# A change to a kernel

A Trainium2 kernel in raw Bass for eight cores. Each change is traced through the code before it is run; then its result is given, and at the end why.

## The inputs

From the reference program:

~~~python
kernel_name = 'mk_seq_postln_d1_jaxref_2048_4446af'
def setup_inputs(seed: int = 0):
    np.random.seed(seed)
    _w = jnp.asarray
    def _L0_attn_setup():
        import jax, jax.numpy as jnp
        import numpy as np
        import math
        NUM_HEADS = 16
        BASE = 10000.0
        def _rope_tables(T, head_size, dtype):
            half = head_size // 2
            thetas = BASE ** (-jnp.arange(half, dtype=jnp.float32) / half)
            ang = jnp.arange(T, dtype=jnp.float32)[:, None] * thetas[None, :]
            return (jnp.sin(ang).astype(dtype), jnp.cos(ang).astype(dtype))
        def _apply_rope(x, sin, cos):
            x1 = x[..., 0::2]
            x2 = x[..., 1::2]
            r1 = x1 * cos - x2 * sin
            r2 = x1 * sin + x2 * cos
            return jnp.stack([r1, r2], axis=-1).reshape(x.shape)
        key = jax.random.key(seed)
        ks = jax.random.split(key, 5)
        B, T, C = (4, 2048, 2048)
        return {'x': jax.random.normal(ks[0], (B, T, C), dtype=jnp.float32), 'w_qkv': jax.random.normal(ks[1], (3 * C, C), dtype=jnp.float32) * (1.0 / math.sqrt(C)), 'b_qkv': jax.random.normal(ks[2], (3 * C,), dtype=jnp.float32) * 0.02, 'w_out': jax.random.normal(ks[3], (C, C), dtype=jnp.float32) * (1.0 / math.sqrt(C)), 'b_out': jax.random.normal(ks[4], (C,), dtype=jnp.float32) * 0.02}
    _L0_attn_in = _L0_attn_setup()
    def _L0_ffn_setup():
        import jax, jax.numpy as jnp
        import numpy as np
        ZERO_POINT = 128.0
        def _dequant(wq, scale):
            return (wq.astype(jnp.float32) - ZERO_POINT) * scale[:, None]
        key = jax.random.key(seed)
        ks = jax.random.split(key, 7)
        H, I = (2048, 8192)
        B, S = (2, 2048)
        hidden_state = jax.random.normal(ks[0], (B, S, H), dtype=jnp.float32)
        gate_w = jax.random.randint(ks[1], (I, H), 0, 256, dtype=jnp.int32)
        up_w = jax.random.randint(ks[2], (I, H), 0, 256, dtype=jnp.int32)
        down_w = jax.random.randint(ks[3], (H, I), 0, 256, dtype=jnp.int32)
        gate_scale = jax.random.uniform(ks[4], (I,), dtype=jnp.float32) * 0.02
        up_scale = jax.random.uniform(ks[5], (I,), dtype=jnp.float32) * 0.02
        down_scale = jax.random.uniform(ks[6], (H,), dtype=jnp.float32) * 0.02
        return {'hidden_state': hidden_state, 'gate_w': gate_w, 'gate_scale': gate_scale, 'up_w': up_w, 'up_scale': up_scale, 'down_w': down_w, 'down_scale': down_scale}
    _L0_ffn_in = _L0_ffn_setup()
    _d = {
        "L0_attn_x": _L0_attn_in["x"],
        "L0_attn_w_qkv": _L0_attn_in["w_qkv"],
        "L0_attn_b_qkv": _L0_attn_in["b_qkv"],
        "L0_attn_w_out": _L0_attn_in["w_out"],
        "L0_attn_b_out": _L0_attn_in["b_out"],
        "L0_ffn_gate_w": _L0_ffn_in["gate_w"],
        "L0_ffn_gate_scale": _L0_ffn_in["gate_scale"],
        "L0_ffn_up_w": _L0_ffn_in["up_w"],
        "L0_ffn_up_scale": _L0_ffn_in["up_scale"],
        "L0_ffn_down_w": _L0_ffn_in["down_w"],
        "L0_ffn_down_scale": _L0_ffn_in["down_scale"],
    }
    _x0 = _d["L0_attn_x"]
    _d["L0_attn_x"] = jax.random.normal(jax.random.fold_in(jax.random.key(seed), 1), (4, 4096, 2048), dtype=_x0.dtype)
    del _x0
    return _d
~~~

## The kernel

This version passes the check below. Parts that the changes do not touch are left out, as marked.

~~~python
import math
import numpy as np
import ml_dtypes
from contextlib import ExitStack
import concourse.bass as bass
import concourse.mybir as mybir
from concourse.bass_utils import run_bass_kernel_spmd
F32 = mybir.dt.float32
BF16 = mybir.dt.bfloat16
I32 = mybir.dt.int32
AF = mybir.ActivationFunctionType
ALU = mybir.AluOpType
AXX = mybir.AxisListType.X
B, T, C, H, D, DH = 4, 4096, 2048, 16, 128, 64
II = 8192
NCORE = 8
NTOK = 2048
NSLOT = 16
# ... lines 19 to 24 stand in the diff
    xP = dt("xP", [2, 4, 128, 16 * 512], F32, kind="ExternalInput").ap()
    xown = dt("xown", [NTOK, C], F32, kind="ExternalInput").ap()
# ... lines 27 to 30 left out
    bq_r = dt("bq_r", [128, H], F32, kind="ExternalInput").ap()
    bk_r = dt("bk_r", [128, H], F32, kind="ExternalInput").ap()
# ... lines 33 to 40 left out
    cos_in = dt("cos_in", [128, T], F32, kind="ExternalInput").ap()
    sin_in = dt("sin_in", [128, T], F32, kind="ExternalInput").ap()
# ... lines 43 to 45 left out
    k_sp = dt("k_sp", [8, 2, 128, T], BF16, kind="Internal").ap()
    q_sp = dt("q_sp", [8, 2, 128, NTOK], BF16, kind="Internal").ap()
    v_sp = dt("v_sp", [H, 128, 32, 128], BF16, kind="Internal").ap()
    hcD = dt("hcD", [7, 2, 128, 32, 512], BF16, kind="Internal").ap()
    dcD = dt("dcD", [2, 7, 128, 32, 512], BF16, kind="Internal").ap()
# ... lines 51 to 54 left out
    def sem(name):
        return EO(nc.semaphore(name))
    def sb(es, name, shape, dtype):
        return es.enter_context(nc.sbuf_tensor(name, shape, dtype))
# ... lines 59 to 67 left out
    eps_sb = sb(eso, "eps_sb", [128, 1], F32)
# ... lines 69 to 71 left out
    with nc.Block() as block:
# ... lines 73 to 77 left out
        def const_sp(E):
            for dst, src in ((bqr_sb, bq_r), (bkr_sb, bk_r), (gsc_sb, gsc_in),
                             (usc_sb, usc_in)):
                E.dma_start(out=dst[:], in_=src).then_inc(c_sp, 16)
            E.wait_ge(c_sp, 64)
        def const_dve(E):
            E.memset(allones[:], 1.0)
            E.memset(eps_sb[:], EPS).then_inc(c_dve, 1)
            E.wait_ge(c_dve, 1)
# ... lines 87 to 112 stand in the diff
            jobs = [(m, 'k', m, 0, sub) for sub in range(2) for m in range(4)]
            load0, last_job = [], []
            for m, (kind, i, half) in enumerate(strips):
                nsub, nslot = (4, 2) if kind == 'v' else (2, 1)
                if m >= 4:
                    jobs += [(m, kind, i, half, sub) for sub in range(nsub)]
                load0.append(len(last_job))
                last = max(n for n in range(len(jobs)) if jobs[n][0] == m)
                last_job += [last] * nslot
            NL = len(last_job)
            own_rope = len([j for j in jobs if j[1] != 'v' and j[3] == 0])
            ropes = [sum(1 for j in jobs[:n] if j[1] != 'v') for n in range(len(jobs) + 1)]
            vals = [sum(1 for j in jobs[:n] if j[1] == 'v') for n in range(len(jobs) + 1)]
            def pool(E):
                def wload(l):
                    m = max(k for k in range(len(strips)) if load0[k] <= l)
                    kind, i, half = strips[m]
                    src = {'k': wkP, 'q': wqP, 'v': wvP}[kind]
                    r = i * 2 + l - load0[m] if kind == 'v' else i
                    if l >= 4:
                        E.wait_ge(proj, 2 * (last_job[l - 4] + 1))
                    E.dma_start(out=wr[l % 4][:], in_=src[r]).then_inc(w_in[l % 4], 16)
                def xload(half, g):
                    E.dma_start(out=xr[half][:, g].rearrange("p k c -> p (k c)"),
                                in_=xP[half, g]).then_inc(x_in[half][g], 16)
                wload(0)
                xload(0, 0)
                xload(0, 1)
                wload(1)
                wload(2)
                wload(3)
                xload(0, 2)
                xload(0, 3)
                for g in range(4):
                    xload(1, g)
                for l in range(4, NL):
                    wload(l)
            def sp(E):
# ... lines 151 to 160 stand in the diff
                    if kind == 'v' and sub == 0:
                        if nv >= 2:
                            E.wait_ge(vadd, 4 * (vals[n] - 4))
                        E.dma_start(out=bvs[nv % 2][:], in_=bv_bc_in[:, i * 512:(i + 1) * 512]
                                    ).then_inc(bv_in[nv % 2], 16)
# ... lines 166 to 171 stand in the diff
                        E.wait_ge(rope, 2 * ropes[n + 1])
                    t0 = half * 2048 + sub * 1024
                    if kind == 'v':
# ... lines 175 to 189 stand in the diff
                    if n >= 2 and jobs[n - 2][1] == 'v':
# ... lines 191 to 194 left out
                    if sub == 0:
# ... lines 196 to 208 left out
                    else:
                        w = wr[l % 4][:].rearrange("p (k s c) -> p k s c", k=16, s=2)
                        for side in range(2):
                            for g in range(2):
                                if m in (0, 19):
                                    E.wait_ge(x_in[half][sub * 2 + g], 16)
                                for k in range(16):
                                    q = side * 2 + g
                                    mm = E.matmul(p[:, q * 512:(q + 1) * 512],
                                                  w[:, k, side, :],
                                                  xr[half][:, sub * 2 + g, k, :],
                                                  start=(k == 0), stop=(k == 15))
                            mm.then_inc(proj, 1)
# ... lines 222 to 234 stand in the diff
                            E.tensor_tensor(
# ... lines 236 to 239 left out
                                ALU.add).then_inc(vadd, 1)
# ... lines 241 to 248 stand in the diff
                        E.wait_ge(proj, 2 * n + 1)
                        E.scalar_tensor_tensor(rt[0][:], p[:, 0:1024], b_sb[:, 2 * i:2 * i + 1],
                                               cosT[:, cs], ALU.add, ALU.mult).then_inc(mul, 1)
                        E.scalar_tensor_tensor(rt[1][:], p[:, 0:1024], b_sb[:, 2 * i:2 * i + 1],
                                               sinT[:, cs], ALU.add, ALU.mult).then_inc(mul, 1)
                        E.wait_ge(proj, 2 * n + 2)
                        E.scalar_tensor_tensor(rt[2][:], p[:, 1024:2048],
                                               b_sb[:, 2 * i + 1:2 * i + 2],
                                               sinT[:, cs], ALU.add, ALU.mult).then_inc(mul, 1)
                        E.scalar_tensor_tensor(rt[3][:], p[:, 1024:2048],
# ... lines 259 to 266 stand in the diff
                        E.wait_ge(mul, 4 * nr)
                        E.tensor_tensor(o[:, 1024:2048], rt[1][:], rt[3][:], ALU.add
                                        ).then_inc(rope, 1)
            with nc.Block() as block:
                block.gpsimd(pool)
                block.sync(sp)
                block.tensor(tensor)
                block.vector(vector)
# ... lines 275 to 280 stand in the diff
        nA11, A22, A12, nA21 = w[:, 0], w[:, 1], wraw[:, 1], wraw[:, 2]
        if n < 4:
# ... lines 283 to 286 left out
            dst, src, sg = ((nA11, wraw[:, 0], -1.0), (A22, wraw[:, 3], 1.0),
                            (A12, A12, 1.0), (nA21, nA21, -1.0))[n]
            E.tensor_scalar(dst, src, sg, -128.0 * sg, ALU.mult, ALU.add).then_inc(wprep, 1)
        else:
            if n == 4:
                E.wait_ge(wprep, 9 * q + 4)
            slot, a, c = ((2, A12, nA11), (3, A22, nA21), (4, nA11, A22),
                          (5, nA21, nA11), (6, A12, A22))[n - 4]
            E.tensor_tensor(w[:, slot], a, c, ALU.subtract).then_inc(wprep, 1)
# ... lines 296 to 299 left out
    wo_in = [sem(f"wo_in{i}") for i in range(4)]
# ... lines 301 to 309 stand in the diff
            rc = [sb(es, f"rc{i}", [128, 512], F32) for i in range(2)]
# ... lines 311 to 314 left out
            vf = [woT[:, 12 + i, :] for i in range(2)]
# ... lines 316 to 322 stand in the diff
            vf_out = [sem(f"vf_out{i}") for i in range(2)]
# ... lines 324 to 333 left out
            steps = [(h, band, jp) for h in range(H) for band in range(4)
                     for jp in range(4 + 4 * band)]
            NP, PER = len(steps), 40
            c0s = [max(0, jp - 4 * band) * 128 for h, band, jp in steps]
# ... lines 338 to 344 stand in the diff
            fill = [max(0, min(NF, NF * (cols[P + 1] - cols[FILL0]) // (cols[FILL1] - cols[FILL0])))
# ... lines 346 to 349 left out
            for P in range(NP + SLAG + 1):
# ... lines 351 to 353 left out
                if P >= SLAG and P - SLAG < NP and final[P - SLAG]:
# ... lines 355 to 357 left out
            def pool(E):
                def xload(j):
                    if j >= 2:
                        E.wait_ge(fproj, 4 * (j - 1))
                    E.dma_start(out=xf[j % 2].rearrange("p k c -> p (k c)"),
                                in_=xP[j // 4, j % 4]).then_inc(xf_in[j % 2], 16)
                E.wait_ge(wsum, 8)
                for i in range(2):
                    E.dma_start(out=wf[:, 8 * i:8 * i + 8].rearrange("p k c -> p (k c)"),
                                in_=wvP[6 + i]).then_inc(wf_in, 16)
                xload(0)
                xload(1)
                for j in range(8):
                    E.wait_ge(fadd, 4 * (j + 1))
                    b0 = 4 * j
                    E.dma_start(out=v_sp[12:16, :, b0:b0 + 4, :].rearrange(
                                    "h p b d -> p h (b d)"),
                                in_=vf[j % 2].rearrange("p (h c) -> p h c", h=4)
                                ).then_inc(vf_out[j % 2], 16)
                    if j + 2 < 8:
                        xload(j + 2)
                for i in range(2):
                    E.wait_ge(vf_out[i], 16 * 4)
                for i in range(4):
                    E.dma_start(out=woT[:, 4 * i:4 * i + 4, :].rearrange("p d c -> p (d c)"),
                                in_=woP[i]).then_inc(wo_in[i], 16)
# ... lines 384 to 405 stand in the diff
                def slot_free(e):
# ... lines 407 to 410 left out
                def scores(P):
                    h, band, jp = steps[P]
                    hb, c0, e = h % 2, c0s[P], step_slot[P]
                    if band == 0 and jp == 0:
                        E.wait_ge(kqv_in[hb], 80 * (h // 2 + 1))
                    slot_free(e)
                    for u in range(2):
                        kcol = u * 2048 + jp * 128
                        mm = E.matmul(sps[e % 2][:, u * 512 + c0:u * 512 + 512],
                                      Kh[hb][:, kcol:kcol + 128],
# ... lines 421 to 423 left out
                def weigh(P):
                    h, band, jp = steps[P]
                    hb, B, c0 = h % 2, band_of(P), c0s[P]
# ... lines 427 to 437 left out
                def sums(P):
                    B = band_of(P)
# ... lines 440 to 472 left out
            def scalar(E):
                scale = 1.0 / math.sqrt(D)
                for P in range(NP + SLAG + 1):
                    if P < NP:
                        c0, e = c0s[P], step_slot[P]
                        if P >= RING:
                            E.wait_ge(wsum, P - RING + 1)
                            E.wait_ge(accd, P - RING + 1)
# ... lines 481 to 485 left out
                    if P >= SLAG and P - SLAG < NP and final[P - SLAG]:
                        B = band_of(P - SLAG)
# ... lines 488 to 497 left out
            def vector(E):
# ... lines 499 to 510 left out
                for P in range(NP + NLAG + 1):
                    if P < NP:
# ... lines 513 to 519 left out
                        if jp == 0:
                            if B >= 2:
                                E.wait_ge(score, sum_slot[B - 2] + 1)
                            E.tensor_copy(acc[B % 2][:], pt[P % RING][:]).then_inc(accd, 1)
# ... lines 524 to 528 left out
                    if P >= NLAG and P - NLAG < NP and final[P - NLAG]:
                        h, band, jp = steps[P - NLAG]
                        B = band_of(P - NLAG)
                        E.wait_ge(recip, B + 1)
                        E.wait_ge(wsum, P - NLAG + 1)
# ... lines 534 to 546 left out
    def phase_outproj():
        es = ExitStack()
        with es:
# ... lines 550 to 554 left out
            mv2 = sb(es, "mv2", [128, 4], F32)
            sd1 = sb(es, "sd1", [128, 2], F32)
            rstd = sb(es, "rstd", [128, 2], F32)
            nmr = sb(es, "nmr", [128, 2], F32)
# ... lines 559 to 566 left out
            aggr = sem("aggr_o")
            sdev = sem("sdev_o")
            rcp = sem("rcp_o")
            shift = sem("shift_o")
            norm = sem("norm_o")
# ... lines 572 to 574 left out
            def sp(E):
                E.dma_start(out=bo_bc[:], in_=bo_bc_in).then_inc(b_in, 16)
                for tb in range(16):
                    if tb >= 2:
                        E.wait_ge(radd, 2 * (tb - 1))
                    E.dma_start(out=xot[tb % 2][:], in_=xown[tb * 128:(tb + 1) * 128, :]
                                ).then_inc(x_in[tb % 2], 16)
                    if tb:
                        E.wait_ge(norm, tb)
                        E.dma_start(out=y1tm_sp[tb - 1], in_=y1nst[(tb - 1) % 2][:]
                                    ).then_inc(y1_out[(tb - 1) % 2], 16)
                E.wait_ge(norm, 16)
                E.dma_start(out=y1tm_sp[15], in_=y1nst[1][:]).then_inc(y1_out[1], 16)
                E.wait_ge(y1_out[0], 128)
                E.wait_ge(y1_out[1], 128)
            def tensor(E):
                def transposes(tb):
                    E.wait_ge(norm, tb + 1)
# ... lines 593 to 616 left out
            def vector(E):
                E.wait_ge(b_in, 16)
                for tb in range(16):
                    tp = tb % 2
                    for fh in range(2):
# ... lines 622 to 624 left out
                        if tb >= 2:
                            E.wait_ge(norm, tb - 1)
# ... lines 627 to 637 left out
                    E.bn_aggr(mv2[:, tp * 2:tp * 2 + 2], bn6[:, tp * 24:(tp + 1) * 24]
                              ).then_inc(aggr, 1)
                    E.wait_ge(sdev, tb + 1)
                    E.reciprocal(rstd[:, tp:tp + 1], sd1[:, tp:tp + 1]).then_inc(rcp, 1)
                    E.wait_ge(rcp, tb + 1)
# ... lines 643 to 648 left out
            def scalar(E):
                def evacuate(tb):
                    for fg in range(2):
                        E.wait_ge(tposed, 2 * tb + fg + 1)
                        E.activation(avy[:, 8 * fg:8 * fg + 8, tb * 128:(tb + 1) * 128],
                                     ttp[fg][:].rearrange("p (a b) -> p a b", a=8),
                                     AF.Identity).then_inc(tev, 1)
                for tb in range(16):
                    tp = tb % 2
                    E.wait_ge(aggr, tb + 1)
                    E.activation(sd1[:, tp:tp + 1], mv2[:, tp * 2 + 1:tp * 2 + 2], AF.Sqrt,
                                 bias=eps_sb[:]).then_inc(sdev, 1)
# ... lines 661 to 664 left out
                    E.activation(y1nst[tp][:], y1f[tp][:], AF.Identity,
                                 bias=nmr[:, tp:tp + 1], scale=rstd[:, tp:tp + 1]
                                 ).then_inc(norm, 1)
                    evacuate(tb)
            def pool(E):
                E.dma_start(out=wraw[:].rearrange("p a k c -> p (a k c)"), in_=gwP[0]
                            ).then_inc(w_in_gu, 16)
                E.wait_ge(w_in_gu, 16)
# ... lines 673 to 684 left out
    def phase_gateup():
        es = ExitStack()
        with es:
# ... lines 688 to 708 left out
            prod_mm = sem("prod_mm")
# ... lines 710 to 716 left out
            hd_out = [sem(f"hd_out{i}") for i in range(2)]
            hs_out = sem("hs_out")
            dr_out = [sem(f"dr_out{i}") for i in range(2)]
            ds_out = sem("ds_out")
# ... lines 721 to 730 left out
            def pool(E):
                def wload(q):
                    if q:
                        E.wait_ge(wprep, 9 * q)
                    src = gwP if q % 2 == 0 else uwP
                    E.dma_start(out=wraw[:].rearrange("p a k c -> p (a k c)"),
                                in_=src[q // 2]).then_inc(w_in_gu, 16)
                def dload(d):
                    if d == 0:
                        E.wait_ge(ysm, 5)
                    elif d >= 2:
                        E.wait_ge(dprep, 5 * (d - 1))
                        E.wait_ge(dr_out[d % 2], 16 * (d // 2))
                    E.dma_start(out=draw[d % 2], in_=dwP[d].rearrange(
                        "p (k c) -> p k c", k=4)).then_inc(d_in[d % 2], 16)
                wload(1)
                dload(0)
                dload(1)
                for q in range(64):
                    if q + 2 < 64:
# ... lines 751 to 756 stand in the diff
                    if s == 0:
                        E.wait_ge(wprep, 9 * (q + 1))
                    for x, i in enumerate(PROD):
# ... lines 760 to 778 left out
                        mm.then_inc(prod_mm, 1)
            def scalar(E):
                def finish(G, n, quad, tile, ready):
                    j, s, row = G // 4, G % 2, quad // 2
                    E.wait_ge(ev_dve, 5 * G + ready)
                    if is_up(G):
# ... lines 785 to 789 left out
                        E.activation(us[:, quad, :], tile[:], AF.Identity,
                                     scale=usc_sb[:, j + 32 * row:j + 32 * row + 1]
                                     ).then_inc(act, 1)
                    else:
# ... lines 794 to 797 left out
                        E.activation(gs[:, s * 4 + quad, :], tile[:], AF.Silu,
                                     scale=gsc_sb[:, j + 32 * row:j + 32 * row + 1]
                                     ).then_inc(act, 1)
                for G in range(129):
                    b = G % 2
                    if G < 128:
# ... lines 804 to 806 left out
                        E.wait_ge(prod_mm, 7 * G + 1)
                        E.activation(c12[b][:], pm[b][0][:], AF.Identity
                                     ).then_inc(ev_act, 1)
                        E.wait_ge(prod_mm, 7 * G + 2)
# ... lines 811 to 818 left out
                    E.wait_ge(prod_mm, 7 * G + 5)
                    E.activation(c11[b][:], pm[b][0][:], AF.Identity).then_inc(ev_act, 1)
                    finish(G, 3, 3, c22[b], 4)
            def vector(E):
# ... lines 823 to 828 left out
                def dstep(d, n):
# ... lines 830 to 833 left out
                    else:
                        if n == 1:
                            E.wait_ge(dcen, d + 1)
                            if d:
                                E.wait_ge(ds_out, 16 * d)
# ... lines 839 to 843 left out
                def hidden(G, n):
                    u, s = up_no(G), G % 2
                    quad = (2, 1, 3, 0)[n - 1]
                    dst = {2: hx[1], 1: hx[0], 3: hd[s][:, 1], 0: hd[s][:, 0]}[quad]
# ... lines 848 to 850 left out
                    if n == 3 and u >= 2:
                        E.wait_ge(hd_out[s], 16 * (u // 2))
# ... lines 853 to 864 left out
                def comb(G, n):
                    b = G % 2
                    pa, pb, pc, pd = pm[b][2], pm[b][0], pm[b][3], pm[b][1]
                    if n == 1:
                        E.wait_ge(prod_mm, 7 * G + 3)
# ... lines 870 to 872 left out
                    elif n == 2:
                        E.wait_ge(prod_mm, 7 * G + 4)
# ... lines 875 to 877 left out
                    elif n == 3:
                        E.wait_ge(prod_mm, 7 * G + 6)
# ... lines 880 to 889 left out
                    else:
                        E.wait_ge(prod_mm, 7 * G + 7)
# ... lines 892 to 955 left out
            def sp(E):
                for G in range(129):
                    if G and is_up(G - 1):
                        u, j, s = up_no(G - 1), (G - 1) // 4, (G - 1) % 2
                        E.wait_ge(hid, 4 * u + 4)
                        E.dma_start(out=hcD[0:2, s, :, j, :].rearrange("i p c -> p i c"),
                                    in_=hd[s]).then_inc(hd_out[s], 16)
                        E.wait_ge(hsum, 5 * (u + 1))
                        E.dma_start(out=hcD[2:7, s, :, j, :].rearrange("i p c -> p i c"),
                                    in_=hs).then_inc(hs_out, 16)
                    if G < 128 and G % 2 == (1 if is_up(G) else 0):
                        d = G // 2
                        cs, kb = d // 32, d % 32
                        E.wait_ge(dprep, 5 * (d + 1))
                        E.dma_start(out=dcD[cs, 0:5, :, kb, :].rearrange("i p c -> p i c"),
                                    in_=dsum).then_inc(ds_out, 16)
                        E.dma_start(out=dcD[cs, 5:7, :, kb, :].rearrange("i p c -> p i c"),
                                    in_=draw[d % 2][:, 0::3]).then_inc(dr_out[d % 2], 16)
                for i in range(2):
                    E.wait_ge(hd_out[i], 16 * 32)
                    E.wait_ge(dr_out[i], 16 * 32)
                E.wait_ge(hs_out, 16 * 64)
                E.wait_ge(ds_out, 16 * 64)
            with nc.Block() as block:
                block.gpsimd(pool)
                block.sync(sp)
                block.tensor(tensor)
                block.vector(vector)
                block.scalar(scalar)
    phase_gateup()
    y1_es.close()
    HSLOT = {3: 0, 4: 1, 1: 2, 2: 3, 5: 4, 6: 5, 7: 6}
    DSLOT = {1: 0, 3: 1, 4: 2, 6: 3, 7: 4, 2: 5, 5: 6}
    DORD = (3, 5, 1, 2, 4, 6, 7)
    def phase_down():
        es = ExitStack()
        with es:
            wd = [sb(es, f"wd{i}", [128, 32, 512], BF16) for i in range(2)]
            hb = [sb(es, f"hb{i}", [128, 32, 512], BF16) for i in range(2)]
            o11 = sb(es, "o11", [128, 8, 512], F32)
# ... lines 996 to 1010 stand in the diff
            wd_in = [sem(f"wd_in{i}") for i in range(2)]
# ... lines 1012 to 1019 left out
            aggr = sem("aggr_d")
            sdev = sem("sdev_d")
            rcp = sem("rcp_d")
            shift = sem("shift_d")
# ... lines 1024 to 1030 stand in the diff
                    for x, i in enumerate(DORD):
                        for s in range(2):
# ... lines 1033 to 1039 left out
            def fin_tile(cs, i, s, b):
                half = 1 if i in (4, 6) else 0
                ch = cs * 2 + (1 if i in (5, 6) else 0)
                return s * 8 + half * 4 + b, ch
            def row_of(r):
                return ((r % 8) // 4) * 8 + (4 if r < 8 else 0) + r % 4
            def row_count(r):
                return 16 * (r // 2 + 1) if r < 8 else 64 + 32 * ((r - 8) // 2 + 1)
            def dve_done(n):
# ... lines 1049 to 1055 stand in the diff
                        E.wait_ge(tile_mm, 8 * (u - 1))
                    for k in range(0, 32, 8):
                        E.dma_start(out=wd[u % 2][:, k:k + 8, :],
                                    in_=dcD[cs, DSLOT[DORD[x]], :, k:k + 8, :]
                                    ).then_inc(wd_in[u % 2], 16)
                def hload(v):
                    x, s = (v // 2) % 7, v % 2
                    if v >= 2:
                        E.wait_ge(tile_mm, 4 * (v - 1))
                    for k in range(0, 32, 8):
# ... lines 1066 to 1071 stand in the diff
                        E.dma_start(out=y2row[r % 2][:, ca:cb], in_=y2_sp[tb][:, ca:cb]
                                    ).then_inc(y2_in[r % 2], 16)
                def rload(f):
                    cs, r = f // 32, f % 32
                    i, s, b = (5, 4, 6, 7)[r // 8], (r % 8) // 4, r % 4
                    tb, ch = fin_tile(cs, i, s, b)
                    if f >= 2:
# ... lines 1079 to 1092 stand in the diff
                for n, cs, x, i, s, b in tiles():
                    if final(i):
# ... lines 1095 to 1107 left out
                        if f >= 48:
                            r = f - 48
# ... lines 1110 to 1138 stand in the diff
                    if n < 4:
# ... lines 1140 to 1145 left out
                    if n >= 8:
                        if ((n - 8) // 8) % 7 == 0:
                            E.wait_ge(ev_act, ((n - 8) // 56) * 8 + (n - 8) % 8 + 1)
                        else:
                            E.wait_ge(ev_dve, dve_done(n - 8))
                    for k in range(32):
                        mm = E.matmul(pm[n % 8][:], hb[v % 2][:, k, b * 128:(b + 1) * 128],
                                      wd[u % 2][:, k, :], start=(k == 0), stop=(k == 31))
                    mm.then_inc(tile_mm, 1)
            def scalar(E):
                for n, cs, x, i, s, b in tiles():
                    t = s * 4 + b
                    if i == 3:
# ... lines 1159 to 1161 left out
                        E.activation(oxx[:, t, :], pm[n % 8][:], AF.Identity)
                        E.activation(o22[:, t, :], pm[n % 8][:], AF.Identity
                                     ).then_inc(ev_act, 1)
# ... lines 1165 to 1180 stand in the diff
                    t = s * 4 + b
                    p = pm[n % 8][:]
                    q11, q22, qxx = o11[:, t, :], o22[:, t, :], oxx[:, t, :]
# ... lines 1184 to 1220 left out
                    if f >= 48:
                        r = f - 48
                        if r >= 2:
                            E.wait_ge(norm, 2 * (r - 1))
                        yb = y2row[r % 2][:, ch * 512:(ch + 1) * 512]
# ... lines 1226 to 1231 left out
                    E.bn_stats(bnacc[:, tb * 24 + ch * 6:tb * 24 + ch * 6 + 6], yb
                               ).then_inc(stat, 1)
# ... lines 1234 to 1248 stand in the diff
                block.scalar(scalar)
# ... lines 1250 to 1254 left out
def _host_tables(par):
# ... lines 1256 to 1262 left out
    cos, sin = np.cos(ang).astype(np.float32).T, np.sin(ang).astype(np.float32).T
    cosT = np.ascontiguousarray(np.concatenate([cos, cos], axis=0))
    sinT = np.ascontiguousarray(np.concatenate([sin, sin], axis=0))
# ... lines 1266 to 1270 left out
def kernel(L0_attn_x, L0_attn_w_qkv, L0_attn_b_qkv, L0_attn_w_out, L0_attn_b_out,
# ... lines 1272 to 1317 left out
    for c in range(NCORE):
        b, par = c // 2, c % 2
        cosT, sinT, mask, rows, order = tabs[par]
# ... lines 1321 to 1338 left out
~~~

## The check

Each version is built for the chip and then run in the instruction-level simulator with its race detector on. The run must end, and the outputs must be finite and agree with the reference within bounds. A version can fail by a data race, a semaphore race, a deadlock, NaN or inf, wrong values, a read of memory that it has not written, or a refusal by the build. The simulator fills memory that was never written with NaN and refuses most reads of bytes that still belong to an earlier tile.

## Change 1, to the kernel above

~~~diff
--- before.py
+++ after.py
@@ -19,6 +19,7 @@
 NEG = -1.0e9
 EPS = 1.0e-5
 WTOP = 198 * 1024
+KTOP = 185984
 def build_program():
     nc = bass.Bass("TRN2", target_bir_lowering=False)
     dt = nc.dram_tensor
@@ -87,26 +88,43 @@
         block.gpsimd(const_pool)
         block.sync(const_sp)
         block.vector(const_dve)
+    Kh = [nc.alloc_sbuf_tensor_at(f"Kh{i}", [128, T], BF16, offset=KTOP + i * 8192)
+          for i in range(2)]
+    Vh = [nc.alloc_sbuf_tensor_at(f"Vh{i}", [128, 32, 128], BF16, offset=KTOP + (2 + i) * 8192)
+          for i in range(2)]
+    Qh = [nc.alloc_sbuf_tensor_at(f"Qh{i}", [128, NTOK], BF16,
+                                  offset=KTOP + 4 * 8192 + i * 4096) for i in range(2)]
+    kqv_in = [sem(f"kqv_in{i}") for i in range(2)]
+    def load_kq(E, h):
+        hb, i, r = h % 2, h // 2, (h % 2) * 64
+        for u in range(2):
+            E.dma_start(out=Kh[hb][u * 64:(u + 1) * 64, :],
+                        in_=k_sp[i, u, r:r + 64, :]).then_inc(kqv_in[hb], 16)
+            E.dma_start(out=Qh[hb][u * 64:(u + 1) * 64, :],
+                        in_=q_sp[i, u, r:r + 64, :]).then_inc(kqv_in[hb], 16)
+    def load_v(E, h):
+        E.dma_start(out=Vh[h % 2][:], in_=v_sp[h]).then_inc(kqv_in[h % 2], 16)
     def phase_qkv():
         es = ExitStack()
         with es:
-            xr = [sb(es, f"xr{i}", [128, 4, 16, 512], BF16) for i in range(2)]
+            xr1 = sb(es, "xr1", [128, 4, 16, 512], BF16)
             cosT = sb(es, "cosT", [128, 2048], F32)
             sinT = sb(es, "sinT", [128, 2048], F32)
             wr = [sb(es, f"wr{i}", [128, 4096], BF16) for i in range(4)]
             rt = [sb(es, f"rt{i}", [128, 1024], BF16) for i in range(4)]
-            ost = [sb(es, f"ost{i}", [128, 2048], BF16) for i in range(2)]
+            ost = [sb(es, f"ost{i}", [128, 2048], BF16) for i in range(4)]
             bvs = [sb(es, f"bvs{i}", [128, 512], F32) for i in range(2)]
+            xr = [sb(es, "xr0", [128, 4, 16, 512], BF16), xr1]
             pj = [ps(es, f"pj{i}", [128, 2048], F32) for i in range(2)]
             x_in = [[sem(f"x_in{h}{g}") for g in range(4)] for h in range(2)]
             w_in = [sem(f"w_in{i}") for i in range(4)]
-            tab_in = sem("tab_in")
+            tab_in = [sem(f"tab_in{i}") for i in range(2)]
             bv_in = [sem(f"bv_in{i}") for i in range(2)]
             proj = sem("proj")
             mul = sem("mul")
             rope = sem("rope")
             vadd = sem("vadd")
-            st_out = [sem(f"st_out{i}") for i in range(2)]
+            st_out = [sem(f"st_out{i}") for i in range(4)]
             strips = [(kind, i, half) for half, kind, cnt in
                       ((0, 'k', 8), (0, 'q', 8), (0, 'v', 3), (1, 'k', 8), (1, 'v', 3))
                       for i in range(cnt)]
@@ -151,10 +169,11 @@
                 def tabs(half):
                     if half:
                         E.wait_ge(rope, 2 * own_rope)
-                    E.dma_start(out=cosT[:], in_=cos_in[:, half * 2048:(half + 1) * 2048]
-                                ).then_inc(tab_in, 16)
-                    E.dma_start(out=sinT[:], in_=sin_in[:, half * 2048:(half + 1) * 2048]
-                                ).then_inc(tab_in, 16)
+                    for c in range(2):
+                        t0 = half * 2048 + c * 1024
+                        for dst, src in ((cosT, cos_in), (sinT, sin_in)):
+                            E.dma_start(out=dst[:, c * 1024:(c + 1) * 1024],
+                                        in_=src[:, t0:t0 + 1024]).then_inc(tab_in[c], 16)
                 nv = 0
                 tabs(0)
                 for n, (m, kind, i, half, sub) in enumerate(jobs):
@@ -166,6 +185,11 @@
                         nv += 1
                     if kind == 'v' and half == 0 and i == 0 and sub == 1:
                         tabs(1)
+                    if n == len(jobs) - 4:
+                        for c in range(4):
+                            E.wait_ge(st_out[c], 16 * (n // 4))
+                        load_kq(E, 0)
+                        load_v(E, 0)
                     if kind == 'v':
                         E.wait_ge(vadd, 4 * vals[n + 1])
                     else:
@@ -175,15 +199,15 @@
                         b0 = half * 16 + sub * 4
                         E.dma_start(out=v_sp[4 * i:4 * i + 4, :, b0:b0 + 4, :].rearrange(
                                         "h p b d -> p h (b d)"),
-                                    in_=ost[n % 2][:].rearrange("p (h c) -> p h c", h=4)
-                                    ).then_inc(st_out[n % 2], 16)
+                                    in_=ost[n % 4][:].rearrange("p (h c) -> p h c", h=4)
+                                    ).then_inc(st_out[n % 4], 16)
                     else:
                         dst = k_sp if kind == 'k' else q_sp
                         E.dma_start(out=dst[i, :, :, t0:t0 + 1024].rearrange("r p t -> p r t"),
-                                    in_=ost[n % 2][:].rearrange("p (r t) -> p r t", r=2)
-                                    ).then_inc(st_out[n % 2], 16)
-                for i in range(2):
-                    E.wait_ge(st_out[i], 16 * (len(jobs) // 2))
+                                    in_=ost[n % 4][:].rearrange("p (r t) -> p r t", r=2)
+                                    ).then_inc(st_out[n % 4], 16)
+                for i in range(4):
+                    E.wait_ge(st_out[i], 16 * (len(jobs) // 4))
             def tensor(E):
                 for n, (m, kind, i, half, sub) in enumerate(jobs):
                     p = pj[n % 2]
@@ -222,13 +246,13 @@
             def vector(E):
                 nr = nv = 0
                 for n, (m, kind, i, half, sub) in enumerate(jobs):
-                    p, o = pj[n % 2], ost[n % 2]
+                    p, o = pj[n % 2], ost[n % 4]
                     if kind == 'v':
                         if sub == 0:
                             E.wait_ge(bv_in[nv % 2], 16 * (nv // 2 + 1))
                             nv += 1
-                        if n >= 2:
-                            E.wait_ge(st_out[n % 2], 16 * (n // 2))
+                        if n >= 4:
+                            E.wait_ge(st_out[n % 4], 16 * (n // 4))
                         ov = o[:].rearrange("p (h b d) -> p b h d", h=4, b=4)
                         for blk in range(4):
                             E.wait_ge(proj, 2 * n + 1 + blk // 2)
@@ -241,8 +265,8 @@
                     else:
                         b_sb = bkr_sb if kind == 'k' else bqr_sb
                         cs = slice(sub * 1024, (sub + 1) * 1024)
-                        if nr in (0, own_rope):
-                            E.wait_ge(tab_in, 32 if nr == 0 else 64)
+                        if (nr < own_rope) == (half == 0) and m in (0, 19):
+                            E.wait_ge(tab_in[sub], 32 * (half + 1))
                         if nr:
                             E.wait_ge(rope, 2 * nr)
                         nr += 1
@@ -259,8 +283,8 @@
                                                b_sb[:, 2 * i + 1:2 * i + 2],
                                                cosT[:, cs], ALU.add, ALU.mult
                                                ).then_inc(mul, 1)
-                        if n >= 2:
-                            E.wait_ge(st_out[n % 2], 16 * (n // 2))
+                        if n >= 4:
+                            E.wait_ge(st_out[n % 4], 16 * (n // 4))
                         E.wait_ge(mul, 4 * nr - 1)
                         E.tensor_tensor(o[:, 0:1024], rt[0][:], rt[2][:], ALU.subtract
                                         ).then_inc(rope, 1)
@@ -275,6 +299,9 @@
     phase_qkv()
     wraw = nc.alloc_sbuf_tensor_at("wraw", [128, 4, 8, 128], BF16, offset=WTOP)
     wc0 = nc.alloc_sbuf_tensor_at("wc0", [128, 7, 8, 128], BF16, offset=WTOP + 8192)
+    wd_head = nc.alloc_sbuf_tensor_at("wd_head", [128, 8, 512], BF16, offset=WTOP)
+    hb_head = nc.alloc_sbuf_tensor_at("hb_head", [128, 8, 512], BF16, offset=WTOP + 8192)
+    first_in = sem("first_in")
     w_in_gu = sem("w_in_gu")
     wprep = sem("wprep")
     def wstep(E, w, q, n, busy):
@@ -301,9 +328,6 @@
     def phase_attn():
         es = ExitStack()
         with es:
-            Kh = [sb(es, f"Kh{i}", [128, T], BF16) for i in range(2)]
-            Qh = [sb(es, f"Qh{i}", [128, NTOK], BF16) for i in range(2)]
-            Vh = [sb(es, f"Vh{i}", [128, 32, 128], BF16) for i in range(2)]
             pt = [sb(es, f"pt{i}", [128, 2, 512], BF16) for i in range(6)]
             acc = [sb(es, f"acc{i}", [128, 2, 512], BF16) for i in range(2)]
             lnt = sb(es, "lnt", [128, 512], F32)
@@ -316,7 +340,6 @@
             sps = [ps(es, f"sps{i}", [128, 1024], F32) for i in range(2)]
             avp = [ps(es, f"avp{i}", [128, 512], F32) for i in range(2)]
             fps = [ps(es, f"fps{i}", [128, 512], F32) for i in range(2)]
-            kqv_in = [sem(f"kqv_in{i}") for i in range(2)]
             wf_in = sem("wf_in")
             bvf_in = sem("bvf_in")
             xf_in = [sem(f"xf_in{i}") for i in range(2)]
@@ -338,7 +361,7 @@
             diag = [jp >= 4 * band for h, band, jp in steps]
             final = [jp == 3 + 4 * band for h, band, jp in steps]
             ndiag = [sum(diag[:P]) for P in range(NP + 1)]
-            LAG, SLAG, NLAG, RING = 2, 3, 5, 6
+            LAG, SLAG, NLAG, RING = 3, 4, 6, 6
             FILL0, FILL1 = 3 * PER // 2, 11 * PER
             cols = [sum(512 - c for c in c0s[:P]) for P in range(NP + 1)]
             NF = 8 * 64
@@ -384,22 +407,17 @@
                 for i in range(4):
                     E.wait_ge(wo_in[i], 16)
             def sp(E):
-                for h in range(H):
-                    hb, i, r = h % 2, h // 2, (h % 2) * 64
+                for h in range(1, H):
                     if h == 2:
                         E.dma_start(out=bvf[:], in_=bv_bc_in[:, 3 * 512:4 * 512]
                                     ).then_inc(bvf_in, 16)
                     if h >= 2:
                         E.wait_ge(wsum, PER * (h - 1))
-                    for u in range(2):
-                        E.dma_start(out=Kh[hb][u * 64:(u + 1) * 64, :],
-                                    in_=k_sp[i, u, r:r + 64, :]).then_inc(kqv_in[hb], 16)
-                        E.dma_start(out=Qh[hb][u * 64:(u + 1) * 64, :],
-                                    in_=q_sp[i, u, r:r + 64, :]).then_inc(kqv_in[hb], 16)
+                    load_kq(E, h)
                     if h == 12:
                         E.wait_ge(vf_out[0], 64)
                         E.wait_ge(vf_out[1], 64)
-                    E.dma_start(out=Vh[hb][:], in_=v_sp[h]).then_inc(kqv_in[hb], 16)
+                    load_v(E, h)
                 for hb in range(2):
                     E.wait_ge(kqv_in[hb], 80 * 8)
             def tensor(E):
@@ -751,6 +769,13 @@
                         wload(q + 2)
                     if q + 2 < 64:
                         dload(q + 2)
+                E.wait_ge(wprep, 9 * 64)
+                E.wait_ge(prod_mm, 14 * 63)
+                E.wait_ge(ds_out, 16 * 32)
+                E.wait_ge(hd_out[0], 16 * 16)
+                E.dma_start(out=wd_head[:], in_=dcD[0, 1, :, 0:8, :]).then_inc(first_in, 16)
+                E.dma_start(out=hb_head[:], in_=hcD[0, 0, :, 0:8, :]).then_inc(first_in, 16)
+                E.wait_ge(first_in, 32)
             def tensor(E):
                 for G in range(128):
                     q, s, b = G // 2, G % 2, G % 2
@@ -996,15 +1021,16 @@
             o22 = sb(es, "o22", [128, 8, 512], F32)
             oxx = sb(es, "oxx", [128, 8, 512], F32)
             y1t = [sb(es, f"y1t{i}", [128, 512], BF16) for i in range(2)]
-            dsbc = sb(es, "dsbc_sb", [128, 1024], F32)
             y2row = [sb(es, f"y2row{i}", [128, C], BF16) for i in range(2)]
+            outst = sb(es, "outst", [128, 4, 512], F32)
             yfb = [sb(es, f"yfb{i}", [128, 512], BF16) for i in range(2)]
             bnacc = sb(es, "bnacc", [128, 16 * 24], F32)
-            mv2 = sb(es, "mv2b", [128, 2], F32)
-            sd1 = sb(es, "sd1b", [128, 1], F32)
-            rstd = sb(es, "rstdb", [128, 1], F32)
-            nmr = sb(es, "nmrb", [128, 1], F32)
-            outst = [sb(es, f"outst{i}", [128, 1024], F32) for i in range(2)]
+            dsbc = sb(es, "dsbc_sb", [128, 1024], F32)
+            mv2 = [sb(es, f"mv2b{i}", [128, 2], F32) for i in range(2)]
+            sd1 = [sb(es, f"sd1b{i}", [128, 1], F32) for i in range(2)]
+            rstd = [sb(es, f"rstdb{i}", [128, 1], F32) for i in range(2)]
+            nmr = [sb(es, f"nmrb{i}", [128, 1], F32) for i in range(2)]
+            rowbuf = [oxx[:, 0:4], oxx[:, 4:8], outst[:]]
             pm = [ps(es, f"pd{i}", [128, 512], F32) for i in range(8)]
             ds_in = sem("ds_in")
             head_in = [sem(f"head_in{i}") for i in range(8)]
@@ -1024,7 +1050,7 @@
             norm = sem("norm_d")
             y2_out = [sem(f"y2_out{i}") for i in range(2)]
             y2_in = [sem(f"y2_in{i}") for i in range(2)]
-            o_out = [sem(f"o_out{i}") for i in range(2)]
+            o_out = [[sem(f"o_out{i}_{k}") for k in range(2)] for i in range(3)]
             def tiles():
                 n = 0
                 for cs in range(2):
@@ -1049,7 +1075,7 @@
                 x = (n // 8) % 7
                 return (n // 56) * 48 + sum(8 for y in range(x) if y) + \
                     (n % 8 + 1 if x else 0)
-            def sp(E):
+            def pool(E):
                 def wload(u):
                     cs, x = u // 7, u % 7
                     if u >= 2:
@@ -1066,6 +1092,19 @@
                         E.dma_start(out=hb[v % 2][:, k:k + 8, :],
                                     in_=hcD[HSLOT[DORD[x]], s, :, k:k + 8, :]
                                     ).then_inc(h_in[v % 2], 16)
+                for p in range(2, 8):
+                    k = slice(4 * p, 4 * p + 4)
+                    E.dma_start(out=wd[0][:, k, :], in_=dcD[0, DSLOT[DORD[0]], :, k, :]
+                                ).then_inc(head_in[p], 16)
+                    E.dma_start(out=hb[0][:, k, :], in_=hcD[HSLOT[DORD[0]], 0, :, k, :]
+                                ).then_inc(head_in[p], 16)
+                hload(1)
+                wload(1)
+                for v in range(26):
+                    hload(v + 2)
+                    if v % 2 and v // 2 + 2 < 14:
+                        wload(v // 2 + 2)
+            def sp(E):
                 def rowload(r):
                     tb = row_of(r)
                     for ca, cb in ((0, 1536),) if r < 8 else ((0, 1024), (1536, 2048)):
@@ -1079,14 +1118,6 @@
                         E.wait_ge(res, f - 1)
                     E.dma_start(out=y1t[f % 2][:], in_=y1tm_sp[tb][:, ch * 512:(ch + 1) * 512]
                                 ).then_inc(y1_in[f % 2], 16)
-                for p in range(8):
-                    k = slice(4 * p, 4 * p + 4)
-                    E.dma_start(out=wd[0][:, k, :], in_=dcD[0, DSLOT[DORD[0]], :, k, :]
-                                ).then_inc(head_in[p], 16)
-                    E.dma_start(out=hb[0][:, k, :], in_=hcD[HSLOT[DORD[0]], 0, :, k, :]
-                                ).then_inc(head_in[p], 16)
-                hload(1)
-                wload(1)
                 E.dma_start(out=dsbc[:], in_=dsbc_in[:, 0:1024]).then_inc(ds_in, 16)
                 rload(0)
                 rload(1)
@@ -1110,29 +1141,29 @@
                             for half in range(2):
                                 E.wait_ge(norm, 2 * r + half + 1)
                                 E.dma_start(out=out[tb * 128:(tb + 1) * 128,
-                                                    half * 1024:(half + 1) * 1024],
-                                            in_=outst[half][:]).then_inc(o_out[half], 16)
+                                                    half * 1024:(half + 1) * 1024].rearrange(
+                                                        "p (a c) -> p a c", a=2),
+                                            in_=rowbuf[r % 3][:, 2 * half:2 * half + 2]
+                                            ).then_inc(o_out[r % 3][half], 16)
                             if r + 2 < 16:
                                 rowload(r + 2)
                     if n == 56:
                         E.wait_ge(scl, 32)
                         E.dma_start(out=dsbc[:], in_=dsbc_in[:, 1024:2048]).then_inc(ds_in, 16)
-                    if b == 3:
-                        v = n // 4
-                        if v + 2 < 28:
-                            hload(v + 2)
-                        if s == 1 and n // 8 + 2 < 14:
-                            wload(n // 8 + 2)
-                E.wait_ge(o_out[0], 256)
-                E.wait_ge(o_out[1], 256)
+                for i in range(3):
+                    for half in range(2):
+                        E.wait_ge(o_out[i][half], 16 * ((18 - i) // 3))
             def tensor(E):
+                E.wait_ge(first_in, 32)
                 for p in range(8):
-                    E.wait_ge(head_in[p], 32)
+                    if p >= 2:
+                        E.wait_ge(head_in[p], 32)
                     for n in range(4):
                         for k in range(4 * p, 4 * p + 4):
+                            hk, wk = (hb_head, wd_head) if p < 2 else (hb[0], wd[0])
                             mm = E.matmul(pm[n][:],
-                                          hb[0][:, k, n * 128:(n + 1) * 128],
-                                          wd[0][:, k, :], start=(k == 0), stop=(k == 31))
+                                          hk[:, k, n * 128:(n + 1) * 128],
+                                          wk[:, k, :], start=(k == 0), stop=(k == 31))
                         if p == 7:
                             mm.then_inc(tile_mm, 1)
                 for n, cs, x, i, s, b in tiles():
@@ -1165,16 +1196,18 @@
                     if cs == 1 and i in (6, 7):
                         r = fin_no(cs, i, s, b) - 48
                         E.wait_ge(aggr, r + 1)
-                        E.activation(sd1[:], mv2[:, 1:2], AF.Sqrt, bias=eps_sb[:]
+                        c = r % 2
+                        E.activation(sd1[c][:], mv2[c][:, 1:2], AF.Sqrt, bias=eps_sb[:]
                                      ).then_inc(sdev, 1)
-                        E.wait_ge(y2_in[r % 2], row_count(r))
+                        E.wait_ge(y2_in[c], row_count(r))
                         E.wait_ge(shift, r + 1)
                         for half in range(2):
-                            if r:
-                                E.wait_ge(o_out[half], 16 * r)
-                            E.activation(outst[half][:],
-                                         y2row[r % 2][:, half * 1024:(half + 1) * 1024],
-                                         AF.Identity, bias=nmr[:], scale=rstd[:]
+                            if r >= 3:
+                                E.wait_ge(o_out[r % 3][half], 16 * (r // 3))
+                            E.activation(rowbuf[r % 3][:, 2 * half:2 * half + 2],
+                                         y2row[c][:, half * 1024:(half + 1) * 1024].rearrange(
+                                             "p (a c) -> p a c", a=2),
+                                         AF.Identity, bias=nmr[c][:], scale=rstd[c][:]
                                          ).then_inc(norm, 1)
             def vector(E):
                 for n, cs, x, i, s, b in tiles():
@@ -1234,15 +1267,17 @@
                     if cs == 1 and i in (6, 7):
                         r = f - 48
                         E.wait_ge(stat, f + 1)
-                        if r:
-                            E.wait_ge(norm, 2 * r)
-                        E.bn_aggr(mv2[:], bnacc[:, tb * 24:(tb + 1) * 24]).then_inc(aggr, 1)
+                        c = r % 2
+                        if r >= 2:
+                            E.wait_ge(norm, 2 * (r - 1))
+                        E.bn_aggr(mv2[c][:], bnacc[:, tb * 24:(tb + 1) * 24]).then_inc(aggr, 1)
                         E.wait_ge(sdev, r + 1)
-                        E.reciprocal(rstd[:], sd1[:]).then_inc(rcp, 1)
+                        E.reciprocal(rstd[c][:], sd1[c][:]).then_inc(rcp, 1)
                         E.wait_ge(rcp, r + 1)
-                        E.tensor_scalar(nmr[:], mv2[:, 0:1], rstd[:], -1.0,
+                        E.tensor_scalar(nmr[c][:], mv2[c][:, 0:1], rstd[c][:], -1.0,
                                         ALU.mult, ALU.mult).then_inc(shift, 1)
             with nc.Block() as block:
+                block.gpsimd(pool)
                 block.sync(sp)
                 block.tensor(tensor)
                 block.vector(vector)
~~~

### Trace

1. Hunks in order.
- `KTOP` is added. `Kh`, `Vh` and `Qh` move to fixed offsets, `kqv_in` moves out of attention with them, and `load_kq` and `load_v` are new.
- In qkv, `xr0` is allocated last, `ost` and `st_out` go from two to four, `tab_in` splits in two, and head 0 is loaded at `n == len(jobs) - 4`.
- `wd_head`, `hb_head` and `first_in` are declared over `wraw` and `wc0`.
- In attention the local K/Q/V buffers go, the lags become 3, 4, 6, and `sp` starts at head 1.
- The gate/up `pool` gains a tail that fills the two head buffers.
- In the down phase, the buffers are reordered, the small statistics are doubled, and rows rotate over `rowbuf`. The weight loads move to `pool`, and the PE head reads `hb_head` and `wd_head`.

2. Fixed offsets. Kh is at 185984 and 194176, Vh at 202368 and 210560, Qh at 218752 and 222848, ending at 226944. This is inside 229376. The older `wc0` already ended at 202752 + 8192 + 14336 = 225280. The aliasing with `wraw` separates by phase, since `wraw` is first filled in the output projection.

3. Does the early head 0 load hit live qkv buffers? Before `xr0` the stack holds 65536 + 16384 + 32768 + 8192 + 16384 + 4096 = 143360 bytes plus the constants, so only `xr0` reaches 185984. Jobs number 44 for half 0 and 28 for half 1, 72 in all, so the load comes at n = 68. By then `sp` has waited on the results of job 67, and the half 0 matmuls that read `xr[0]` ended by job 43. The operands are dead.

4. Are the spill sources complete at n = 68? Each of the four `st_out` sems has 17 increments from jobs 0 to 67, and `16 * (n // 4)` is 272, which is all of them. Half 1 v strip 0 is jobs 60 to 63, so `v_sp[0]` is whole, and so are `k_sp[0]` and `q_sp[0]`. Head 0 contributes 5 x 16 = 80, which is what `kqv_in[hb], 80 * (h // 2 + 1)` asks for. The final wait for 640 counts eight heads.

5. Four `ost` slots: job 4 waits for 16 on `st_out[0]`, job 71 for 16 x 17 on `st_out[3]`. Each count covers every earlier store from that slot. The final `len(jobs) // 4` is 18 per slot. Tables: m = 0 waits `tab_in[sub]` for 32, m = 19 for 64, and both subs are covered. Second-half table loads follow `rope, 2 * own_rope`.

6. Attention lags: at trip P the scalar engine needs `wsum` at P - 5, made with weigh step P - 6, which the PE issues some trips earlier with a lag of 3. No cycle shows in the printed lines. Parts of `weigh` and `sums` are left out.

7. The gate/up tail. `wprep, 576` ends all reads of `wraw` by the weight preparation. `prod_mm, 882` = 7 x 126 covers G up to 125, the last pair with q = 62; the lines choosing the weight buffer are left out, but even q fits `wc0`. `ds_out, 512` covers d = 0 to 31, and each next `dsum` write waits for the former store, so `dcD[0, 1]` is complete. `hd_out[0], 256` covers j up to 15, where 0 to 7 are needed. `first_in` reaches 32, and `pool` waits for it. The fill itself is ordered.

8. Do `wd_head` and `hb_head` survive into the down phase? They occupy 202752 to 210944 and 210944 to 219136. The down stack adds up, from its base of constants: `wd` 65536, `hb` 65536 (131072), `o11`, `o22`, `oxx` 49152 (180224), `y1t` 2048 (182272), `y2row` 8192 (190464), `outst` 8192 (198656), `yfb` 2048 (200704), `bnacc` 1536 (202240), `dsbc` 4096 (206336). So `dsbc` lies at base + 202240 to base + 206336. With a base of zero its bytes from 202752 on are in `wd_head`; with a few hundred bytes or a few KiB of constants nearly all or all of it is. The printed lines from `o11` to `bnacc` leave no gap, and the order was changed so that `dsbc` comes after the other large buffers.

9. Is the write of `dsbc` ordered after the head reads? `sp` in the down phase now begins with
`E.dma_start(out=dsbc[:], in_=dsbc_in[:, 0:1024]).then_inc(ds_in, 16)`
and no wait stands before it. The PE begins with `E.wait_ge(first_in, 32)`, already met, and for p = 0 and 1 reads `wd_head[:, k, :]`, k = 0 to 7, for n = 0 to 3. The Trainium skill's architecture page states that engines run in parallel and synchronize only through semaphores. No semaphore links these two: `ds_in` is not awaited by the PE before it reads, and `tile_mm` is not awaited by `sp`. The DMA overwrites the first rows of `wd_head` while the PE reads them. That is an unordered write and read of the same SBUF bytes.

10. A second place: `pool` loads `wd[0]` only for `for p in range(2, 8)`, k = 8 to 31. The tiles n = 4 to 7 (u = 0, s = 1) run `for k in range(32)` with `wd[u % 2][:, k, :]`, so k = 0 to 7 of `wd[0]` are read. `wload(0)` is never called, since the calls are `wload(1)` and `wload(v // 2 + 2)`. Those bytes hold nothing written under `wd0`, only remains of earlier phases. This is a read of another tile's data, but it comes after the 128 head matmuls. `hb[0]` has the same hole, but its first use past the head follows `hload(2)`.

11. Remaining places. `outst` as [128, 4, 512] and the slices of `oxx` match the rearranged output. `o_out` counts are 6, 5, 5 from `(18 - i) // 3`. `norm, 2 * (r - 1)` protects the doubled `mv2`, `rstd` and `nmr`. Whether `qxx` is still read for i = 6 and 7 while row 0 fills `oxx[:, 0:4]` lies in left-out lines. Moving loads to gpsimd is legal, as these are plain copies in one dtype.

12. Weighing: step 9 is unordered on every schedule and arises at the very start of the down phase. Step 10 is certain too but is met only at tile 4. The forecast is a data race on `wd_head` against the load of `dsbc`, with the unwritten part of `wd[0]` as the fault that would follow.

Verdict before the run: it fails with a data race (chance of passing: 4 in 100).

### Result

The version read memory that it had not written, or went out of bounds.

~~~text
RuntimeError: Attempt to read data for sbuf tensor wd0 (id: 79) accessed memory that's potentially conflicting with
  - avy (line 59, 
~~~

## Trying a fix

Step 10 found this. `wd0` in the message is `wd[0]`: its k = 0 to 7 is not loaded before tile 4 reads it, over bytes that `avy` held earlier. The message is cut after `avy`. The `dsbc` write of step 9 is mended too.

~~~diff
--- before.py
+++ after.py
@@ -1099,4 +1099,6 @@
                     E.dma_start(out=hb[0][:, k, :], in_=hcD[HSLOT[DORD[0]], 0, :, k, :]
                                 ).then_inc(head_in[p], 16)
+                E.dma_start(out=wd[0][:, 0:8, :], in_=dcD[0, DSLOT[DORD[0]], :, 0:8, :]
+                            ).then_inc(head_in[0], 16)
                 hload(1)
                 wload(1)
@@ -1119,4 +1121,5 @@
                     E.dma_start(out=y1t[f % 2][:], in_=y1tm_sp[tb][:, ch * 512:(ch + 1) * 512]
                                 ).then_inc(y1_in[f % 2], 16)
+                E.wait_ge(tile_mm, 4)
                 E.dma_start(out=dsbc[:], in_=dsbc_in[:, 0:1024]).then_inc(ds_in, 16)
                 rload(0)
@@ -1167,4 +1170,5 @@
                         if p == 7:
                             mm.then_inc(tile_mm, 1)
+                E.wait_ge(head_in[0], 16)
                 for n, cs, x, i, s, b in tiles():
                     if n < 4:
~~~

Tiles 4 to 7 now find all of `wd[0]` written, after a wait for 16 on the otherwise idle `head_in[0]`. `wload(2)` still follows `tile_mm` at 8, hence that wait. The `dsbc` load follows the four head tiles, which need nothing from `sp`, so no cycle arises. No space is added. The main risk is a hidden fault in left-out lines, such as a read of `oxx` while `rowbuf` is filled. Chance of passing: 77 in 100.

The patched version passed the check.

The pass confirms the cause of step 10 and the reload of `wd[0]`; the patched version was not run on a chip. The reload copies again the rows that `wd_head` holds. "The `dsbc` write of step 9 is mended too" rests on a guessed base: whether it overlaps is not shown. That wait, not tested alone, likely adds unneeded order, and it also holds back `rload(0)` and `rload(1)`.

## Why change 1 failed

In the check, most reads must find bytes that were written for the tensor they name. The section on the check gives the rule, and the message reports the breach. Before the change `for p in range(8)` filled all 32 rows of `wd[0]`, and the PE waited for every `head_in[p]` in the head loop, ahead of tile 4. A chip would multiply by stale bytes and give wrong results (not run).

The trace in hindsight. Step 10 found the cause, but step 12 ranked it behind step 9. Step 9's "unordered write and read of the same SBUF bytes" rests on step 8, which took the base as "a few hundred bytes or a few KiB of constants". The constants' sizes are not all printed, so that was a guess. Step 12's claim that step 9 "is unordered on every schedule" needs the same overlap, so it is no firmer. The sum of 202240 recounts correctly, but `dsbc` clears `hb_head`, which ends at 219136, once the base is 16896 or more. The qkv sum, 208896 plus base within 229376, allows a base up to 20480. The same bound keeps `y1t`, also loaded early, below `wd_head` (182272 + 20480 = 202752). The reordering fits that window. That the base lies there is an inference, and the patched version cannot test it, since it makes the `dsbc` load wait. Step 10 needed no offset and held on every schedule, so it should have come first.

To carry over. When part of a buffer's first load is moved to another tensor, list every later loop that reads that part under the old name, not just the loop that was rewritten. An overlap that depends on an unprinted base offset should not outrank a missing write that the printed loops prove.
